# A change to a kernel

A Trainium2 kernel in raw Bass. Each change is traced through the code before it is run; then its result is given, and at the end why.

## The inputs

From the reference program:

~~~python
kernel_name = 'mk_decoder_preln_d1_seqx_r4_e7ee21'
~~~

The reference program's inputs, by name, type and shape:

~~~text
x: float32 [4, 1024, 256]
ctx_1024: float32 [4, 77, 256]
mask_BxSxS2_ik0: int32 [4, 1024, 77]
L0_attn_qkv_w: float32 [768, 256]
L0_attn_qkv_b: float32 [768]
L0_attn_out_w: float32 [256, 256]
L0_attn_out_b: float32 [256]
L0_xattn_Wq: float32 [256, 256]
L0_xattn_bq: float32 [256]
L0_xattn_Wk: float32 [256, 256]
L0_xattn_bk: float32 [256]
L0_xattn_Wv: float32 [256, 256]
L0_xattn_bv: float32 [256]
L0_xattn_Wo: float32 [256, 256]
L0_xattn_bo: float32 [256]
L0_ffn_index_b: int32 [512]
L0_ffn_index_t: int32 [512]
L0_ffn_sw1: float32 [128, 256]
L0_ffn_sb1: float32 [128]
L0_ffn_sw2: float32 [128, 256]
L0_ffn_sb2: float32 [128]
L0_ffn_sw3: float32 [256, 128]
L0_ffn_sb3: float32 [256]
L0_ffn_s_ln_g: float32 [128]
L0_ffn_s_ln_b: float32 [128]
L0_ffn_sg_w: float32 [1, 256]
L0_ffn_sg_b: float32 [1]
L0_ffn_eg_w: float32 [8, 256]
L0_ffn_eg_b: float32 [8]
L0_ffn_exp_bias: float32 [8]
L0_ffn_ew1: float32 [8, 128, 256]
L0_ffn_eb1: float32 [8, 128]
L0_ffn_ew2: float32 [8, 128, 256]
L0_ffn_eb2: float32 [8, 128]
L0_ffn_ew3: float32 [8, 256, 128]
L0_ffn_eb3: float32 [8, 256]
L0_ffn_sel_ln_g: float32 [128]
L0_ffn_sel_ln_b: float32 [128]
~~~

## The kernel

This version passes the check below. Parts that the changes do not touch are left out, as marked.

~~~python
from collections import namedtuple
from contextlib import ExitStack
import concourse.bass as bass
from concourse import mybir
F32 = mybir.dt.float32
BF16 = mybir.dt.bfloat16
I32 = mybir.dt.int32
U32 = mybir.dt.uint32
ALU = mybir.AluOpType
ACT = mybir.ActivationFunctionType
P = 128
NB, S, D = 4, 1024, 256
TPB = S // P
NT = NB * TPB
CH = D // P
NH, HD = 16, 16
HC = NH // CH
HV = HD + 1
RG = 4
KX = 77
HF = 128
NE = 8
MT = 512 // P
EPS = 1e-6
LN_EPS = 1e-5
FAR = 3e38
LOW = 1e30
XSCALE = 1.0 / 16.0
GT = 4
NG = NT // GT
GW = GT * P
AHEAD = 8
BLOCKS = (2, 3, 0, 1)
NS = NT + 5
NBLK = MT + NE - 1
NMG = -(-NBLK // GT)
LAST = NG + NMG - 1
def wait(eng, sem, value):
    if value > 0:
        eng.wait_ge(sem, value)
def decoder_block(nc, A):
    ctx = ExitStack()
    with ctx:
        def sb(name, shape, dt=F32):
            return ctx.enter_context(nc.sbuf_tensor(name, shape, dt))
        def sem(name):
            return ctx.enter_context(nc.semaphore(name))
        ident = sb("ident", [P, P])
        ident16 = sb("ident16", [P, P], BF16)
        causal = sb("causal", [P, P])
        own_wide = sb("own_wide", [P, HC * HV])
        head8 = sb("head8", [P, HC])
        parity = sb("parity", [P, 2])
        iota8 = sb("iota8", [P, NE])
        neg_half = sb("neg_half", [P, 4])
        mean128 = sb("mean128", [P, P])
        zero1 = sb("zero1", [P, 1])
        w_qkv = sb("w_qkv", [P, CH, 3 * D])
# ... lines 59 to 91 left out
        xmask = sb("xmask", [P, NT, KX], I32)
# ... lines 93 to 106 left out
        h1 = sb("h1", [P, 2, D])
        h1t = sb("h1t", [P, 3, CH, GW])
        arena = sb("arena", [P, 3, 4 * CH * GW])
        vp = sb("vp", [P, 3, NH // 2, 96])
        k_tok = sb("k_tok", [P, 2, D])
        state = sb("state", [P, 3, CH, 2, HD])
        den = sb("den", [P, NH])
        rden = sb("rden", [P, 2, NH])
        rdx = sb("rdx", [P, D])
        rden_t = sb("rden_t", [P, 2, D])
        s_t = sb("s_t", [P, RG, 4, P])
        attn_t = sb("attn_t", [P, 2, CH, P])
        h2 = sb("h2", [P, 2, D])
        h2t = sb("h2t", [P, 2, CH, P])
        sc = sb("sc", [P, 2, KX])
        mx = sb("mx", [P, 2])
        nmx = sb("nmx", [P, 2])
        prob = sb("prob", [P, 2, KX])
        psum_ = sb("psum_", [P, 2])
        rsum = sb("rsum", [P, 2])
        prob_t = sb("prob_t", [KX, 2, P])
        def kt(slot, ch):
            return arena[:, slot, ch * GW:(ch + 1) * GW]
        def qall(slot, ch):
            return arena[:, slot, (CH + ch) * GW:(CH + ch + 1) * GW]
        def qpar(slot, ch, par):
            k = 2 * CH + 2 * ch + par
            return arena[:, slot, k * GW:(k + 1) * GW]
        def ksum(slot, ch):
            return arena[:, 2, (CH * slot + ch) * GW:(CH * slot + ch + 1) * GW]
        def qkc(slot, ch):
            k = 2 * CH + CH * slot + ch
            return arena[:, 2, k * GW:(k + 1) * GW]
        prep_ = arena[:, 1, :]
        w_xk, w_xq, w_xv, w_xo = (prep_[:, n * CH * D:(n + 1) * CH * D].rearrange("p (c n) -> p c n", c=CH)
# ... lines 142 to 212 left out
        sbank = [ctx.enter_context(nc.psum_tensor(f"sbank{i}", [P, 512], F32)) for i in range(RG)]
        bank = [ctx.enter_context(nc.psum_tensor(f"bank{i}", [P, 512], F32)) for i in range(4)]
        ident_in, consts_in = sem("ident_in"), sem("consts_in")
        w_qkv_in, b_qkv_in, w_attn_in, w_x_in, w_ffn_in, w_moe_in = (
            sem(f"{n}_in") for n in ("w_qkv", "b_qkv", "w_attn", "w_x", "w_ffn", "w_moe"))
        x_in = [sem(f"x_in{g}") for g in range(NG)]
        mask_in = [sem(f"mask_in{g}") for g in range(2)]
        rows_stored = [sem(f"rows_stored{g}") for g in range(NG)]
        out_stored = sem("out_stored")
        (t1_done, qk_done, v_done, s_done, ktr_done, st_done, t2_done, sc_done, num_done, den_done, ptr_done,
         rdt_done, out_done, px_done, prep_pe, t3_done, x1_done, x12_done, ztr_done, y_done) = (
            sem(f"pe_{n}") for n in ("t1", "qk", "v", "s", "ktr", "st", "t2", "xscore", "num", "den", "ptr",
                                     "rdt", "out", "px", "prep", "t3", "x1", "x12", "ztr", "y"))
        (s_copied, h1_ready, h1t_ready, ktok_ready, qpar_ready, h2t_ready, exp_done, pt_ready, rdx_ready,
         rdt_ready, prep_act, h3_ready, h3t_ready, hx_ready, th_ready) = (
            sem(f"act_{n}") for n in ("s", "h1", "h1t", "ktok", "qpar", "h2t", "exp", "pt", "rdx", "rdt",
                                      "prep", "h3", "h3t", "hx", "th"))
        (x1_ready, x2_ready, stat_done, mv_ready, s_masked, qk_ready, qkc_ready, ksum_ready, state_ready,
         v_ready, max_done, nmx_ready, attn_ready, den_ready, rden_ready, rsum_done, xmask_ready, prep_dve,
         init_dve, first_stat, mv_first_ready, u_ready, z_ready, zstat_done, zmv_ready, out_ready) = (
            sem(f"dve_{n}") for n in ("x1", "x2", "stat", "mv", "s_masked", "qk", "qkc", "ksum", "state",
                                      "v", "max", "nmx", "attn", "den", "rden", "rsum", "xmask", "prep",
                                      "init", "first_stat", "mv_first", "u", "z", "zstat", "zmv", "out"))
        (init_pool, s_pooled, ve_ready, rr_ready, nr_ready, h2_ready, x_biased, xbias_ready,
         first_chain, zve_ready, zr_ready, x2_biased) = (
            sem(f"pool_{n}") for n in ("init", "s", "ve", "rr", "nr", "h2", "x_biased", "xbias",
                                       "first", "zve", "zr", "x2_biased"))
        (hgt_pe, logit_pe, be3_pe, wmean_pe, rank_pe, oht_pe, mxa_done, mztr_done, gbe_done) = (
# ... lines 241 to 260 left out
        rows = A["rows"].rearrange("n (a d) -> (n a) d", a=2)[0:NT * P, :]
# ... lines 262 to 268 left out
        def tok(t):
            return slice((t % GT) * P, (t % GT + 1) * P)
        def starts(t):
            return t % TPB == 0
        def is_tile(t):
            return 0 <= t < NT
        def is_group(n):
            return 0 <= n < NG
        def is_moe(n):
            return NG <= n <= LAST
        def blocks_of(k):
            return range(GT * k, min(GT * k + GT, NBLK))
        def updates(t):
            return t - t // TPB
        @block.sync
        def _(sp):
            def load(dst, src, done):
                sp.dma_start(dst, src).then_inc(done, 16)
            def wide(name, n=P):
                return A[name].partition_broadcast(n)
            def chunks(name):
                return A[name].rearrange("(c p) n -> p c n", p=P)
# ... lines 291 to 324 left out
            def store_out(g):
                sp.wait_ge(out_ready, GT * (g + 1))
                sp.dma_start(out_v[g], x[:, g * GT:(g + 1) * GT, :]).then_inc(out_stored, 16)
# ... lines 328 to 342 left out
        def _(pe):
            def transpose(dst, src):
                return pe.transpose(dst, src, ident[:, :])
            def tr_h1(t, dst):
                wait(pe, h1_ready, t + 1)
                for ch in range(CH):
                    mm = transpose(dst[:, ch * P:(ch + 1) * P], h1[:, t % 2, ch * P:(ch + 1) * P])
                mm.then_inc(t1_done, 1)
            def qk_block(g, blk, dst):
                wait(pe, h1t_ready, GT * (g + 1))
                cb = BLOCKS[blk]
                for ch in range(CH):
                    mm = pe.matmul(dst[:, :], w_qkv[:, ch, cb * P:(cb + 1) * P], h1t[:, g % 3, ch, :],
                                   start=(ch == 0), stop=(ch == CH - 1))
                mm.then_inc(qk_done, 1)
            def values(t):
                wait(pe, h1t_ready, t + 1)
                for ch in range(CH):
                    mm = pe.matmul(bank[0][:, 0:D], h1t[:, (t // GT) % 3, ch, tok(t)], w_qkv[:, ch, 2 * D:3 * D],
                                   start=(ch == 0), stop=(ch == CH - 1))
                mm.then_inc(v_done, 1)
            def scores(t):
                slot = (t // GT) % 2
                wait(pe, qk_ready, 4 * (t // GT) + 2)
                wait(pe, qpar_ready, 4 * (t // GT + 1))
                wait(pe, s_masked, 2 * t)
                wait(pe, s_copied, 2 * t)
                for ch in range(CH):
                    for par in range(2):
                        for r in range(RG):
                            rows = slice(32 * r, 32 * r + 32)
                            col = (2 * ch + par) * P
                            mm = pe.matmul(sbank[r][:, col:col + P], kt(slot, ch)[rows, tok(t)],
                                           qpar(slot, ch, par)[rows, tok(t)], start=True, stop=True)
                mm.then_inc(s_done, 1)
            def from_state(t):
                slot = (t // GT) % 2
                wait(pe, h1t_ready, min(t + 1 + AHEAD + 1, NT))
                wait(pe, x2_ready, t - 2)
                wait(pe, state_ready, 2 * updates(t - 1) + 2)
                for ch in range(CH):
                    for r in range(RG):
                        rows = slice(32 * r, 32 * r + 32)
                        pe.matmul(bank[3][rows, ch * P:(ch + 1) * P],
                                  state[rows, (t - 1) % 3, ch, :, :].rearrange("p s e -> p (s e)"),
                                  qall(slot, ch)[rows, tok(t)], start=(ch == 0), stop=False, skip_group_check=True)
            def numerators(t):
                wait(pe, h1t_ready, min(t + 1 + AHEAD + 1, NT))
                wait(pe, x2_ready, t - 2)
                first = starts(t)
                wait(pe, s_masked, 2 * t + 2)
                wait(pe, s_pooled, 2 * t + 2)
                wait(pe, v_ready, t + 1)
                for ch in range(CH):
                    for par in range(2):
# ... lines 398 to 404 left out
            def step(pe, i):
                K, M, B, F, V = i, i - 1, i - 3, i + AHEAD, i + 1
# ... lines 407 to 409 left out
                if is_tile(B):
                    wait(pe, h2_ready, B + 1)
                    wait(pe, pt_ready, B)
                    for ch in range(CH):
                        mm = transpose(bank[1][:, ch * P:(ch + 1) * P], h2[:, B % 2, ch * P:(ch + 1) * P])
                    mm.then_inc(t2_done, 1)
                if is_tile(F):
                    wait(pe, x2_ready, i - 3)
                    tr_h1(F, bank[3])
                if g < NG:
                    wait(pe, x1_ready, i - 1)
                    qk_block(g, i % GT, bank[0])
                if is_tile(K):
                    wait(pe, qk_ready, 4 * (K // GT) + 2)
                    if is_tile(B):
                        wait(pe, h2t_ready, B + 1)
                    for ch in range(CH):
                        mm = transpose(bank[1][:, ch * P:(ch + 1) * P], kt((K // GT) % 2, ch)[:, tok(K)])
                    mm.then_inc(ktr_done, 1)
                if is_tile(K):
                    wait(pe, qkc_ready, 2 * (K // GT) + 2)
                    wait(pe, rdt_ready, K)
                    for ch in range(CH):
                        mm = pe.matmul(bank[2][:, ch * HC:(ch + 1) * HC], qkc((K // GT) % 2, ch)[:, tok(K)], head8[:, :],
                                       start=(ch == 0), stop=(ch == CH - 1), skip_group_check=True)
                    mm.then_inc(den_done, 1)
                if is_tile(M) and not starts(M):
                    from_state(M)
                if is_tile(V):
                    wait(pe, qk_ready, min(4 * NG, 4 * g + i % GT + 1))
                    wait(pe, x1_ready, i - 1)
                    values(V)
                if is_tile(K) and (K + 1) % TPB:
                    wait(pe, ktok_ready, K + 1)
                    wait(pe, den_ready, K + 1)
                    wait(pe, v_ready, K + 1)
                    for ch in range(CH):
                        for r in range(RG):
# ... lines 448 to 453 left out
                if is_tile(B):
                    if is_tile(K):
                        wait(pe, ktok_ready, K + 1)
                    wait(pe, h2t_ready, B + 1)
                    off = (B // TPB) * KX
                    for ch in range(CH):
# ... lines 460 to 467 left out
                if is_tile(B):
                    wait(pe, exp_done, B + 1)
                    transpose(bank[1][0:KX, 0:P], prob[:, B % 2, :]).then_inc(ptr_done, 1)
                if is_tile(M):
                    wait(pe, attn_ready, M + 1)
                    if is_tile(V):
                        wait(pe, v_ready, V + 1)
                    for ch in range(CH):
                        mm = pe.matmul(bank[0][:, 0:D], attn_t[:, M % 2, ch, :], w_out[:, ch, :],
                                       start=(ch == 0), stop=(ch == CH - 1))
                    mm.then_inc(out_done, 1)
                if is_tile(K):
                    wait(pe, rdx_ready, K + 1)
                    wait(pe, state_ready, 2 * (updates(K) + ((K + 1) % TPB != 0)))
                    for ch in range(CH):
                        mm = transpose(bank[2][:, ch * P:(ch + 1) * P], rdx[:, ch * P:(ch + 1) * P])
                    mm.then_inc(rdt_done, 1)
                if is_tile(B):
                    wait(pe, pt_ready, B + 1)
                    if is_tile(M):
                        wait(pe, attn_ready, M + 1)
                    pe.matmul(bank[3][:, 0:D], prob_t[:, B % 2, :], w_value[0:KX, B // TPB, :], start=True, stop=True)\
                        .then_inc(px_done, 1)
                if i >= NT:
                    y_products(pe, i - NT - 2)
            def prep(pe):
                pe.wait_ge(w_x_in, 16 * 7)
                pe.wait_ge(qk_ready, 4)
                for n, (w, out) in enumerate(((w_xk, 0), (w_xv, 2))):
                    for fo in range(CH):
                        for ec in range(CH):
                            mm = pe.matmul(sbank[out + fo][:, 0:NB * KX], w[:, ec, fo * P:(fo + 1) * P],
                                           ctx_t[:, ec, :], start=(ec == 0), stop=(ec == CH - 1))
                        mm.then_inc(prep_pe, 1)
                for eo in range(CH):
                    pe.wait_ge(prep_act, 2)
                    for fc in range(CH):
                        mm = pe.matmul(sbank[eo][:, 0:NB * KX], w_xq[:, fc, eo * P:(eo + 1) * P],
                                       xk_t[:, fc, :], start=(fc == 0), stop=(fc == CH - 1))
                    mm.then_inc(prep_pe, 1)
                pe.wait_ge(prep_act, 4)
                pe.wait_ge(prep_dve, 1)
                for fc in range(CH):
                    mm = pe.matmul(sbank[2][:, 0:NB * KX], bq_wide[:, fc, :], xk_t[:, fc, :],
                                   start=(fc == 0), stop=(fc == CH - 1))
                mm.then_inc(prep_pe, 1)
                for pr in range(2):
                    if pr:
                        pe.wait_ge(prep_act, 5)
                    for i in range(2):
                        bt = 2 * pr + i
                        for fc in range(CH):
                            mm = pe.matmul(sbank[3 - 3 * pr][0:KX, i * D:(i + 1) * D], xv_t[:, fc, bt * KX:(bt + 1) * KX],
                                           w_xo[:, fc, :], start=(fc == 0), stop=(fc == CH - 1))
                    mm.then_inc(prep_pe, 1)
                pe.wait_ge(prep_act, 6)
                pe.wait_ge(prep_dve, 3)
                pe.matmul(sbank[1][:, 0:D], lnb_wide[:, :], w_3[:, :], start=True, stop=False, skip_group_check=True)
                pe.matmul(sbank[1][:, D:2 * D], mean128[:, :], w_3c[:, :], start=False, stop=True,
                          skip_group_check=True).then_inc(prep_pe, 1)
# ... lines 528 to 545 left out
            def gate_products(pe, n, expert=None):
                if is_group(n):
# ... lines 548 to 550 left out
                    for blk in range(2):
                        for ch in range(CH):
                            mm = pe.matmul(sbank[2 + blk][:, :], w_12[:, ch, blk * HF:(blk + 1) * HF], h3t[:, n % 2, ch, :],
                                           start=(ch == 0), stop=(ch == CH - 1))
                        mm.then_inc((x1_done, x12_done)[blk], 1)
                elif is_moe(n):
                    k = n - NG
                    wait(pe, h3t_ready, 2 * (n + 1))
                    wait(pe, th_ready, NG)
                    wait(pe, z_ready, NG)
                    wait(pe, mz_ready, 2 * k)
                    for j, b in enumerate(blocks_of(k)):
# ... lines 563 to 567 left out
                        if j == 1:
                            mm.then_inc(mxa_done, 1)
                    mm.then_inc(x12_done, 1)
            def z_features(pe, n):
                if is_moe(n):
                    k = n - NG
                    wait(pe, mz_ready, 2 * (k + 1))
                    wait(pe, zmv_ready, NT)
                    wait(pe, mzt_ready, k)
                    for j, b in enumerate(blocks_of(k)):
                        mm = transpose(bank[0][:, j * P:(j + 1) * P], m_z[:, j, :])
                    mm.then_inc(mztr_done, 1)
            def y_products(pe, n, expert=None):
                if is_group(n):
                    wait(pe, x1_ready, NT)
                    wait(pe, rdt_ready, NT)
                    wait(pe, pt_ready, NT)
                    wait(pe, z_ready, n + 1)
                    wait(pe, zmv_ready, GT * n)
                    for j in range(GT):
                        mm = transpose(bank[0][:, j * P:(j + 1) * P], z_t[:, n % 2, j * P:(j + 1) * P])
                    mm.then_inc(ztr_done, 1)
                    wait(pe, out_ready, GT * n)
                    for j in range(GT):
                        mm = pe.matmul(bank[1 + j // 2][:, (j % 2) * D:(j % 2 + 1) * D], z_t[:, n % 2, j * P:(j + 1) * P],
                                       w_3c[:, :], start=True, stop=True)
                        mm.then_inc(y_done, 1)
                elif is_moe(n):
                    k = n - NG
                    wait(pe, mzt_ready, k + 1)
                    wait(pe, out_ready, NT)
                    wait(pe, ys_ready, GT * k)
                    for j, b in enumerate(blocks_of(k)):
                        w = we_3[:, bass.ds(expert[b], 1), :].rearrange("p o n -> p (o n)")
                        mm = pe.matmul(bank[1 + j // 2][:, (j % 2) * D:(j % 2 + 1) * D], z_t[:, n % 2, j * P:(j + 1) * P],
                                       w, start=True, stop=True)
                        mm.then_inc(y_done, 1)
            def expert_bias(pe):
                pe.wait_ge(w_moe_in, 16 * 9)
                pe.wait_ge(cols_ready, 2)
                wait(pe, x2_ready, NT)
                for e in range(NE):
                    mm = pe.matmul(bank[3][0:NE, 0:D], lnb_cols[:, e, :], we_3[:, e, :], start=(e == 0),
                                   stop=(e == NE - 1))
                mm.then_inc(be3_pe, 1)
            def expert_means(pe, part):
                wait(pe, be3_ready, 1)
                wait(pe, w3e_ready, part)
                pe.matmul(bank[3][:, :], g_wide[:, :], we_3[:, 2 * part:2 * part + 2, :], start=True, stop=True)\
                    .then_inc(wmean_pe, 1)
            def route_features(pe, half):
                wait(pe, w3e_ready, 4)
                wait(pe, hg_ready, 2 * half + 2)
                wait(pe, hgt_ready, half)
                for j in range(2):
                    for ch in range(CH):
                        mm = transpose(bank[3][:, (2 * j + ch) * P:(2 * j + ch + 1) * P],
                                       hg[:, 2 * half + j, ch * P:(ch + 1) * P])
                mm.then_inc(hgt_pe, 1)
            def route_logits(pe):
                pe.wait_ge(hgt_ready, 2)
                for m in range(MT):
                    for ch in range(CH):
                        mm = pe.matmul(bank[3][:, m * 16:m * 16 + NE + 1], hgt[:, m, ch, :], w_gate[:, ch, :],
                                       start=(ch == 0), stop=(ch == CH - 1))
                mm.then_inc(logit_pe, 1)
# ... lines 634 to 646 left out
            def onehot_features(pe):
                pe.wait_ge(rank_read, 1)
                for m in range(MT):
                    mm = transpose(bank[3][0:NE, m * P:(m + 1) * P], onehot[:, m, :])
                mm.then_inc(oht_pe, 1)
            def gathered_bias(pe, half):
                pe.wait_ge(oht_ready, 1)
                wait(pe, ga_ready, 2 * half)
                for j in range(2):
                    mm = pe.matmul(bank[3][:, j * D:(j + 1) * D], onehot_t[:, 2 * half + j, :], be_3[:, :],
                                   start=True, stop=True)
                mm.then_inc(gbe_done, 1)
# ... lines 659 to 714 left out
        def _(act):
            def copy(dst, src):
                return act.activation(dst, src, ACT.Copy)
            def flat(t):
                return t.rearrange("p c n -> p (c n)")
            def norm_h1(t, mean_rstd, rstd):
                wait(act, t1_done, t - 1)
                act.activation(h1[:, t % 2, :], x[:, t, :], ACT.Identity, bias=mean_rstd, scale=rstd)\
                    .then_inc(h1_ready, 1)
            def evict_h1(t, src):
                wait(act, t1_done, t + 1)
                copy(h1t[:, (t // GT) % 3, :, tok(t)], src[:, 0:D].rearrange("p (c n) -> p c n", c=CH))\
                    .then_inc(h1t_ready, 1)
            def parities(g, ch):
                for par in range(2):
                    wait(act, qk_ready, 4 * g + 3 + ch)
                    wait(act, s_done, GT * (g - 1))
                    act.activation(qpar(g % 2, ch, par), qall(g % 2, ch), ACT.Identity, scale=parity[:, par:par + 1])\
                        .then_inc(qpar_ready, 1)
            def step(act, i):
                K, M, B, F = i, i - 1, i - 3, i + AHEAD
# ... lines 736 to 743 left out
                if is_tile(M):
                    for r in range(2):
                        wait(act, s_done, M + 1)
                        wait(act, num_done, M)
                        copy(flat(s_t[:, r, :, :]), sbank[r][:, :]).then_inc(s_copied, 1)
                if is_tile(B):
                    wait(act, t2_done, B + 1)
                    wait(act, sc_done, B - 1)
                    copy(flat(h2t[:, B % 2]), bank[1][:, 0:D]).then_inc(h2t_ready, 1)
                if i >= NT:
                    evict_features(i - NT)
                if is_tile(F):
                    evict_h1(F, bank[3])
                if is_tile(K):
                    wait(act, ktr_done, K + 1)
                    wait(act, st_done, updates(K - 1))
                    copy(k_tok[:, K % 2, :], bank[1][:, 0:D]).then_inc(ktok_ready, 1)
                if g < NG and blk >= 2:
                    parities(g, blk - 2)
                if is_tile(B):
                    wait(act, nmx_ready, B + 1)
                    wait(act, ptr_done, B - 1)
                    wait(act, rsum_done, B - 1)
                    act.activation(prob[:, B % 2, :], sc[:, B % 2, :], ACT.Exp, bias=nmx[:, B % 2:B % 2 + 1], scale=XSCALE,
                                   accum_out=psum_[:, B % 2:B % 2 + 1]).then_inc(exp_done, 1)
                    wait(act, ptr_done, B + 1)
                    wait(act, px_done, B - 1)
                    copy(prob_t[:, B % 2, :], bank[1][0:KX, 0:P]).then_inc(pt_ready, 1)
                if is_tile(K):
                    wait(act, rden_ready, K + 1)
                    wait(act, rdt_done, K)
                    copy(rdx[:, :].rearrange("p (h e) -> p h e", e=HD),
                         rden[:, K % 2, :].unsqueeze(2).to_broadcast([P, NH, HD])).then_inc(rdx_ready, 1)
                    wait(act, rdt_done, K + 1)
                    wait(act, attn_ready, K - 1)
                    copy(rden_t[:, K % 2, :], bank[2][:, 0:D]).then_inc(rdt_ready, 1)
                if i == NT - 2:
                    norm_h3(0)
                if i >= NT:
                    norm_h3(i - NT + 1)
                    gates(i - NT - 1)
            def prep(act):
                act.wait_ge(w_x_in, 16 * 7)
                for n, (dst, i) in enumerate(((xk_t, 1), (xv_t, 2))):
                    for fo in range(CH):
                        act.wait_ge(prep_pe, 2 * n + fo + 1)
                        act.activation(dst[:, fo, :], sbank[2 * n + fo][:, 0:NB * KX], ACT.Identity,
                                       bias=b_xqkv[:, i, fo:fo + 1]).then_inc(prep_act, 1)
                for eo in range(CH):
                    act.wait_ge(prep_pe, 5 + eo)
                    copy(w_score[:, eo, :], sbank[eo][:, 0:NB * KX]).then_inc(prep_act, 1)
                act.wait_ge(prep_pe, 7)
                copy(c_score[:, :], sbank[2][:, 0:NB * KX]).then_inc(prep_act, 1)
            def norm_h3(G):
                if not is_group(G):
                    return
                for j in range(2):
                    t = GT * G + j
                    s = t + 4
                    wait(act, nr_ready, s + 1)
                    wait(act, v_done, NT - GT)
                    wait(act, t3_done, G)
                    wait(act, x2_ready, t + 1)
                    act.activation(h3[:, j, :], x[:, t, :], ACT.Identity, bias=nr[:, s, 2:3], scale=rr[:, s, 2:3])\
                        .then_inc(h3_ready, 1)
            def evict_features(n):
                if is_group(n) or is_moe(n):
                    size = P * (GT if is_group(n) else len(blocks_of(n - NG)))
                    for ch in range(CH):
                        wait(act, t3_done, n + 1)
                        wait(act, x12_done, n - 1)
                        copy(h3t[:, n % 2, ch, 0:size], sbank[ch][:, 0:size]).then_inc(h3t_ready, 1)
# ... lines 816 to 835 left out
            def evict_z(n):
                if is_moe(n):
                    k = n - NG
                    size = P * len(blocks_of(k))
                    wait(act, mztr_done, k + 1)
                    wait(act, y_done, GT * (n - 1))
                    copy(z_t[:, n % 2, 0:size], bank[0][:, 0:size]).then_inc(mzt_ready, 1)
            def evict_routed(half):
                act.wait_ge(hgt_pe, half + 1)
                copy(hgt[:, 2 * half:2 * half + 2, :, :].rearrange("p m c n -> p (m c n)"), bank[3][:, :])\
                    .then_inc(hgt_ready, 1)
# ... lines 847 to 884 left out
        def _(dve):
            def heads(t):
                return t.rearrange("p (a s e) -> p a s e", s=2, e=HD)
            def qk_evict(n, src):
                g, blk = n // 4, n % 4
                wait(dve, qk_done, n + 1)
                wait(dve, s_done, GT * (g - 1))
                wait(dve, num_done, GT * (g - 2))
                cb = BLOCKS[blk]
                dst = kt(g % 2, blk) if blk < 2 else qall(g % 2, blk - 2)
                dve.tensor_scalar(dst, src[:, :], b_qk[:, cb:cb + 1], EPS, ALU.add, ALU.max).then_inc(qk_ready, 1)
            def v_evict(t):
                wait(dve, v_done, t + 1)
                wait(dve, num_done, t - 2)
                v_of = vp[:, t % 3].rearrange("p a (s e) -> p a s e", s=2)[:, :, :, 0:HD]
                dve.tensor_tensor(v_of, heads(bank[0][:, 0:D]), heads(b_v[:, :]), ALU.add).then_inc(v_ready, 1)
            def sum_keys(g, ch):
                wait(dve, qk_ready, 4 * g + ch + 1)
                wait(dve, ksum_ready, 2 * g + ch - 1)
                wait(dve, qkc_ready, 2 * g - 2)
                before = 0.0 if g % 2 == 0 else ksum((g - 1) % 2, ch)[:, GW - 1:GW]
                dve.tensor_tensor_scan(ksum(g % 2, ch), kt(g % 2, ch), zero1[:, 0:1].to_broadcast([P, GW]), before,
                                       ALU.add, ALU.add).then_inc(ksum_ready, 1)
            def by_queries(g, ch):
                wait(dve, qk_ready, 4 * g + 3 + ch)
                wait(dve, ksum_ready, 2 * g + ch + 1)
                wait(dve, den_done, GT * (g - 1))
                dve.tensor_tensor(qkc(g % 2, ch), ksum(g % 2, ch), qall(g % 2, ch), ALU.mult).then_inc(qkc_ready, 1)
# ... lines 913 to 927 left out
            def step(dve, i):
# ... lines 929 to 967 left out
                if i % GT == 0 and i // GT < NG:
                    G = i // GT
                    wait(dve, xbias_ready, G - 1)
                    wait(dve, max_done, GT * (G - 1))
                    dve.tensor_scalar(xbias[:, G % 2, :, :], xmask[:, GT * G:GT * (G + 1), :], 0, -FAR,
                                      ALU.is_equal, ALU.mult).then_inc(xmask_ready, 1)
                if g < NG:
                    qk_evict(4 * g + i % GT, bank[0])
                if is_tile(K):
                    wait(dve, den_done, K + 1)
                    wait(dve, rden_ready, K)
                    dve.tensor_scalar(den[:, :], bank[2][:, 0:NH], EPS, None, ALU.max).then_inc(den_ready, 1)
                if is_tile(V):
                    v_evict(V)
                if is_tile(K):
                    wait(dve, den_ready, K + 1)
                    wait(dve, rdx_ready, K - 1)
                    dve.reciprocal(rden[:, K % 2, :], den[:, :]).then_inc(rden_ready, 1)
                if is_tile(B):
                    dve.wait_ge(init_pool, 1)
                    dve.wait_ge(sc_done, B + 1)
                    wait(dve, exp_done, B - 1)
                    dve.wait_ge(xbias_ready, B // GT + 1)
                    dve.tensor_tensor_reduce(sc[:, B % 2, :], bank[1][:, 0:KX], xbias[:, (B // GT) % 2, B % GT, :], 1.0, -LOW,
                                             ALU.add, ALU.max, mx[:, B % 2:B % 2 + 1]).then_inc(max_done, 1)
                if is_tile(K) and (K + 1) % TPB:
                    new_state(K)
                if is_tile(B):
                    wait(dve, max_done, B + 1)
                    dve.tensor_scalar(nmx[:, B % 2:B % 2 + 1], mx[:, B % 2:B % 2 + 1], -XSCALE, None, ALU.mult)\
                        .then_inc(nmx_ready, 1)
                if is_tile(M):
                    wait(dve, num_done, M + 1)
                    wait(dve, rdt_ready, M + 1)
                    wait(dve, out_done, M - 1)
                    dve.tensor_tensor(attn_t[:, M % 2, :, :].rearrange("p c n -> p (c n)"), bank[3][:, 0:D],
                                      rden_t[:, M % 2, :], ALU.mult).then_inc(attn_ready, 1)
                if is_tile(B):
                    wait(dve, exp_done, B + 1)
                    dve.reciprocal(rsum[:, B % 2:B % 2 + 1], psum_[:, B % 2:B % 2 + 1]).then_inc(rsum_done, 1)
                if i >= NT:
                    if i == NT + 1:
                        expert_constants()
                    at(i - NT - 1)
                if g < NG:
                    if i % GT in (1, 2):
                        sum_keys(g, i % GT - 1)
                    if i % GT == 3:
                        for ch in range(CH):
                            by_queries(g, ch)
            def prep(dve):
                dve.wait_ge(w_x_in, 16 * 7)
                dve.tensor_copy(bq_wide[:, :, :], b_xqkv[:, 0, :].unsqueeze(2).to_broadcast([P, CH, P]))\
                    .then_inc(prep_dve, 1)
                dve.wait_ge(w_ffn_in, 16 * 7)
                dve.tensor_copy(lnb_wide[:, :], ln_b[:, 0:1].to_broadcast([P, P])).then_inc(prep_dve, 1)
                dve.tensor_scalar(hb_1[:, :], b_12[:, 0:1], 0.5, None, ALU.mult)
                dve.tensor_scalar(w_3c[:, :], w_3[:, :], ln_g[:, 0:1], None, ALU.mult).then_inc(prep_dve, 1)
                for pr in range(2):
                    dve.wait_ge(prep_pe, 8 + pr)
                    for i in range(2):
                        last = dve.tensor_tensor(w_value[:, 2 * pr + i, :], sbank[3 - 3 * pr][0:KX, i * D:(i + 1) * D],
                                                 b_xo[:, :], ALU.add)
                    last.then_inc(prep_dve, 1)
                dve.wait_ge(prep_pe, 10)
                dve.tensor_tensor(y_bias[:, :], sbank[1][:, 0:D], b_3[:, :], ALU.add)
                dve.tensor_tensor(w_3c[:, :], w_3c[:, :], sbank[1][:, D:2 * D], ALU.subtract).then_inc(prep_dve, 1)
# ... lines 1035 to 1084 left out
            def z_variance(n):
                if is_group(n):
                    for j in range(GT):
                        wait(dve, ztr_done, n + 1)
                        wait(dve, zmv_ready, GT * n)
                        dve.bn_stats(z_stats[:, j, :], bank[0][:, j * P:(j + 1) * P]).then_inc(zstat_done, 1)
                    for j in range(GT):
                        wait(dve, zstat_done, GT * n + j + 1)
                        wait(dve, zve_ready, n)
                        dve.bn_aggr(z_mv[:, j, :], z_stats[:, j, :]).then_inc(zmv_ready, 1)
            def at(q):
                y_evict(q - 2)
                gated(q)
                z_variance(q - 1)
# ... lines 1099 to 1113 left out
            def expert_bias():
                dve.wait_ge(be3_pe, 1)
                dve.tensor_tensor(be_3[:, :], bank[3][0:NE, 0:D], be_3[:, :], ALU.add).then_inc(be3_ready, 1)
            def expert_weights(part):
                dve.wait_ge(wmean_pe, part + 1)
                own = we_3[:, 2 * part:2 * part + 2, :].rearrange("p e n -> p (e n)")
                dve.scalar_tensor_tensor(out=own, in0=own, scalar=ln_g[:, 1:2], in1=bank[3][:, :],
                                         op0=ALU.mult, op1=ALU.subtract).then_inc(w3e_ready, 1)
            def gathered_stats():
                dve.wait_ge(gathered, 16 * MT)
                for m in range(MT):
                    dve.bn_stats(g_stats[:, m, :], g_x2[:, m, :]).then_inc(g_stat, 1)
                for m in range(MT):
                    dve.wait_ge(g_stat, m + 1)
                    dve.bn_aggr(g_mv[:, m, :], g_stats[:, m, :]).then_inc(g_agg, 1)
            def add_gate_bias():
                dve.wait_ge(logit_pe, 1)
                logits = bank[3][:, 0:MT * 16].rearrange("p (m n) -> p m n", m=MT)[:, :, 0:NE + 1]
                dve.tensor_tensor(logit[:, :, :], logits, b_gate[:, :].unsqueeze(1).to_broadcast([P, MT, NE + 1]),
                                  ALU.add).then_inc(logit_ready, 1)
            links = [0]
            def then_wait(ins):
                links[0] += 1
                ins.then_inc(gate_chain, 1)
                dve.wait_ge(gate_chain, links[0])
# ... lines 1139 to 1184 left out
            def weigh():
                then_wait(dve.tensor_tensor(oh_score[:, :, :], onehot[:, :, :], score[:, :, 0:NE], ALU.mult))
                then_wait(dve.tensor_copy(pair[:, :, 0], score[:, :, NE]))
                then_wait(dve.tensor_reduce(pair[:, :, 1], oh_score[:, :, :], mybir.AxisListType.X, ALU.add))
                then_wait(dve.tensor_reduce(pair_max[:, :], pair[:, :, :], mybir.AxisListType.X, ALU.max))
                dve.tensor_tensor(pair_d[:, :, :], pair[:, :, :], pair_max[:, :].unsqueeze(2).to_broadcast([P, MT, 2]),
                                  ALU.subtract).then_inc(pair_ready, 1)
            def weights():
                dve.wait_ge(pair_exp, 1)
                then_wait(dve.tensor_reduce(pair_sum[:, :], pair_e[:, :, :], mybir.AxisListType.X, ALU.add))
                then_wait(dve.reciprocal(pair_r[:, :], pair_sum[:, :]))
                then_wait(dve.tensor_tensor(mix[:, :, :], pair_e[:, :, :],
                                            pair_r[:, :].unsqueeze(2).to_broadcast([P, MT, 2]), ALU.mult))
                then_wait(dve.tensor_scalar(one_less[:, :], mix[:, :, 0], -1.0, 1.0, ALU.mult, ALU.add))
                for m in range(MT):
                    last = dve.tensor_scalar(g_a[:, m, :], g_x2[:, m, :], one_less[:, m:m + 1], None, ALU.mult)
                then_wait(last)
            def add_expert_bias(half):
                dve.wait_ge(gbe_done, half + 1)
                for j in range(2):
                    m = 2 * half + j
                    dve.scalar_tensor_tensor(out=g_a[:, m, :], in0=bank[3][:, j * D:(j + 1) * D], scalar=mix[:, m, 1:2],
                                             in1=g_a[:, m, :], op0=ALU.mult, op1=ALU.add).then_inc(ga_ready, 1)
            def add_shared(m):
                dve.wait_ge(gathered_out, 16 * MT)
                dve.wait_ge(ga_ready, m + 1)
                dve.scalar_tensor_tensor(out=g_a[:, m, :], in0=g_of[:, m, :], scalar=mix[:, m, 0:1], in1=g_a[:, m, :],
                                         op0=ALU.mult, op1=ALU.add).then_inc(gb_ready, 1)
            def add_expert(m):
                dve.wait_ge(gathered_ys[m], 16)
                dve.wait_ge(gb_ready, m + 1)
                dve.scalar_tensor_tensor(out=g_out[:, m, :], in0=g_ys[:, m, :], scalar=mix[:, m, 1:2], in1=g_a[:, m, :],
                                         op0=ALU.mult, op1=ALU.add).then_inc(gout_ready, 1)
            def first_stats_of(lo, hi):
                for t in range(lo, hi):
                    dve.wait_ge(x_in[t // GT], 16)
                    dve.bn_stats(first_stats[:, t, :], x[:, t, :]).then_inc(first_stat, 1)
                for t in range(lo, hi):
                    dve.wait_ge(first_stat, t + 1)
                    dve.bn_aggr(mv_first[:, t, :], first_stats[:, t, :]).then_inc(mv_first_ready, 1)
            first_stats_of(0, GT)
            dve.wait_ge(b_qkv_in, 16 * 2)
            dve.tensor_scalar(b_qk[:, :], b_qk[:, :], EPS, None, ALU.add).then_inc(init_dve, 1)
            first_stats_of(GT, AHEAD)
            dve.wait_ge(init_dve, 1)
# ... lines 1230 to 1235 left out
            for ch in range(CH):
                by_queries(0, ch)
            first_stats_of(AHEAD, AHEAD + 1)
            dve.wait_ge(consts_in, 16 * 4)
            dve.wait_ge(ident_in, 16)
            dve.tensor_copy(ident16[:, :], ident[:, :]).then_inc(init_dve, 1)
            dve.tensor_copy(head8[:, :], own_wide[:, :].rearrange("p (h v) -> p h v", h=HC)[:, :, HD])\
                .then_inc(init_dve, 1)
            prep(dve)
            dve.wait_ge(mask_in[0], 16)
            dve.wait_ge(mask_in[1], 16)
            for i in range(NT + 4):
                step(dve, i)
# ... lines 1249 to 1279 left out
        def _(pool):
# ... lines 1281 to 1295 left out
            def step(pool, i):
# ... lines 1297 to 1319 left out
                if i % GT == 0 and i // GT < NG:
                    G = i // GT
# ... lines 1322 to 1328 left out
            def norm_h3(G):
                if not is_group(G):
                    return
                for j in range(2, GT):
                    t = GT * G + j
                    s = t + 4
                    wait(pool, v_done, NT - GT)
                    wait(pool, nr_ready, s + 1)
                    wait(pool, t3_done, G)
                    wait(pool, x2_ready, t + 1)
                    pool.tensor_scalar(h3[:, j, :], x[:, t, :], nm[:, s, 2:3], rr[:, s, 2:3], ALU.add, ALU.mult)\
                        .then_inc(h3_pooled, 1)
            def at(q):
# ... lines 1342 to 1349 left out
                if is_group(q - 1):
                    G = q - 1
# ... lines 1352 to 1366 left out
            def gather(m, dst, src, index, done):
                pool.indirect_dma_start(out=dst[:, m, :], out_offset=None, in_=src,
                                        in_offset=bass.IndirectOffsetOnAxis(index[:, m:m + 1], 0)).then_inc(done, 16)
            def normalize_gathered():
                pool.wait_ge(g_agg, MT)
                pool.tensor_scalar(g_var[:, :], g_mv[:, :, 1], LN_EPS, 1.0, ALU.add, ALU.mult).then_inc(g_ve, 1)
                pool.tensor_scalar(g_nm[:, :], g_mv[:, :, 0], -1.0, 1.0, ALU.mult, ALU.mult).then_inc(g_ve, 1)
                pool.wait_ge(g_ve, 2)
                pool.tensor_tensor(g_rstd[:, :], g_var[:, :], neg_half[:, 0:MT], ALU.pow).then_inc(g_nr, 1)
                pool.wait_ge(g_nr, 1)
                for m in range(MT):
                    pool.tensor_scalar(hg[:, m, :], g_x2[:, m, :], g_nm[:, m:m + 1], g_rstd[:, m:m + 1], ALU.add, ALU.mult)\
                        .then_inc(hg_ready, 1)
# ... lines 1380 to 1430 left out
def kernel(**inputs):
# ... lines 1432 to 1437 left out
    both = lambda n, axis=1: np.concatenate([a[n + "1"], a[n + "2"]], axis=axis)
    arrays = {
# ... lines 1440 to 1472 left out
        "iota8": np.tile(np.arange(NE, dtype=np.float32), (P, 1)),
# ... lines 1474 to 1476 left out
    A = {k: nc.dram_tensor(f"in_{k}", v.shape, mybir.dt.from_np(v.dtype), kind="ExternalInput").ap()
         for k, v in arrays.items()}
    A["rows"] = nc.dram_tensor("rows", (NB * S, 2 * D), F32, kind="Internal").ap()
    A["out"] = nc.dram_tensor("out_0", (NB * S, D), F32, kind="ExternalOutput").ap()
# ... lines 1481 to 1484 left out
~~~

## The check

Each version is built for the chip and then run in the instruction-level simulator with its race detector on. The run must end, and the outputs must be finite and agree with the reference within bounds. A version can fail by a data race, a semaphore race, a deadlock, NaN or inf, wrong values, a read of memory that it has not written, or a refusal by the build. The simulator fills memory that was never written with NaN and refuses most reads of bytes that still belong to an earlier tile. The race detector takes semaphore waits and drains, with what follows from them, as order. Queue order serves between TensorE's matmuls and transposes, except in the row-tile case below; on another engine it does not order a compute instruction's write after an earlier compute instruction's read, whatever the distance. It also counts as data races, when nothing orders them, two engines on one PSUM bank and 32-partition quadrant, reads included; two matmuls from different row tiles of one tiling mode into one bank and quadrant; and two Pool instructions in which different Q7 cores both read or both write the same 16 partitions, the cores being counted from each operand's start partition. A wait on an engine's compute instruction covers its earlier compute instructions. Most reads of SBUF or PSUM bytes last written under another tensor's name are refused, padding included.

## Change 1, to the kernel above

~~~diff
--- before.py
+++ after.py
@@ -49,7 +49,7 @@
         ident16 = sb("ident16", [P, P], BF16)
         causal = sb("causal", [P, P])
         own_wide = sb("own_wide", [P, HC * HV])
-        head8 = sb("head8", [P, HC])
+        same_head = sb("same_head", [P, P])
         parity = sb("parity", [P, 2])
         iota8 = sb("iota8", [P, NE])
         neg_half = sb("neg_half", [P, 4])
@@ -110,9 +110,6 @@
         vp = sb("vp", [P, 3, NH // 2, 96])
         k_tok = sb("k_tok", [P, 2, D])
         state = sb("state", [P, 3, CH, 2, HD])
-        den = sb("den", [P, NH])
-        rden = sb("rden", [P, 2, NH])
-        rdx = sb("rdx", [P, D])
         rden_t = sb("rden_t", [P, 2, D])
         s_t = sb("s_t", [P, RG, 4, P])
         attn_t = sb("attn_t", [P, 2, CH, P])
@@ -132,6 +129,9 @@
         def qpar(slot, ch, par):
             k = 2 * CH + 2 * ch + par
             return arena[:, slot, k * GW:(k + 1) * GW]
+        def qpair(slot, ch):
+            k = 2 * CH + 2 * ch
+            return arena[:, slot, k * GW:(k + 2) * GW].rearrange("p (s n) -> p s n", s=2)
         def ksum(slot, ch):
             return arena[:, 2, (CH * slot + ch) * GW:(CH * slot + ch + 1) * GW]
         def qkc(slot, ch):
@@ -220,18 +220,18 @@
         rows_stored = [sem(f"rows_stored{g}") for g in range(NG)]
         out_stored = sem("out_stored")
         (t1_done, qk_done, v_done, s_done, ktr_done, st_done, t2_done, sc_done, num_done, den_done, ptr_done,
-         rdt_done, out_done, px_done, prep_pe, t3_done, x1_done, x12_done, ztr_done, y_done) = (
+         out_done, px_done, prep_pe, t3_done, x1_done, x12_done, ztr_done, y_done) = (
             sem(f"pe_{n}") for n in ("t1", "qk", "v", "s", "ktr", "st", "t2", "xscore", "num", "den", "ptr",
-                                     "rdt", "out", "px", "prep", "t3", "x1", "x12", "ztr", "y"))
-        (s_copied, h1_ready, h1t_ready, ktok_ready, qpar_ready, h2t_ready, exp_done, pt_ready, rdx_ready,
-         rdt_ready, prep_act, h3_ready, h3t_ready, hx_ready, th_ready) = (
-            sem(f"act_{n}") for n in ("s", "h1", "h1t", "ktok", "qpar", "h2t", "exp", "pt", "rdx", "rdt",
+                                     "out", "px", "prep", "t3", "x1", "x12", "ztr", "y"))
+        (s_copied, h1_ready, h1t_ready, ktok_ready, qpar_ready, h2t_ready, exp_done, pt_ready,
+         prep_act, h3_ready, h3t_ready, hx_ready, th_ready) = (
+            sem(f"act_{n}") for n in ("s", "h1", "h1t", "ktok", "qpar", "h2t", "exp", "pt",
                                       "prep", "h3", "h3t", "hx", "th"))
         (x1_ready, x2_ready, stat_done, mv_ready, s_masked, qk_ready, qkc_ready, ksum_ready, state_ready,
-         v_ready, max_done, nmx_ready, attn_ready, den_ready, rden_ready, rsum_done, xmask_ready, prep_dve,
+         v_ready, max_done, nmx_ready, attn_ready, den_ready, rsum_done, xmask_ready, prep_dve,
          init_dve, first_stat, mv_first_ready, u_ready, z_ready, zstat_done, zmv_ready, out_ready) = (
             sem(f"dve_{n}") for n in ("x1", "x2", "stat", "mv", "s_masked", "qk", "qkc", "ksum", "state",
-                                      "v", "max", "nmx", "attn", "den", "rden", "rsum", "xmask", "prep",
+                                      "v", "max", "nmx", "attn", "den", "rsum", "xmask", "prep",
                                       "init", "first_stat", "mv_first", "u", "z", "zstat", "zmv", "out"))
         (init_pool, s_pooled, ve_ready, rr_ready, nr_ready, h2_ready, x_biased, xbias_ready,
          first_chain, zve_ready, zr_ready, x2_biased) = (
@@ -368,12 +368,11 @@
                 wait(pe, s_masked, 2 * t)
                 wait(pe, s_copied, 2 * t)
                 for ch in range(CH):
-                    for par in range(2):
-                        for r in range(RG):
-                            rows = slice(32 * r, 32 * r + 32)
-                            col = (2 * ch + par) * P
-                            mm = pe.matmul(sbank[r][:, col:col + P], kt(slot, ch)[rows, tok(t)],
-                                           qpar(slot, ch, par)[rows, tok(t)], start=True, stop=True)
+                    for r in range(RG):
+                        rows = slice(32 * r, 32 * r + 32)
+                        both = sbank[r][:, 2 * ch * P:2 * (ch + 1) * P].rearrange("p (s n) -> p s n", s=2)
+                        mm = pe.matmul(both, kt(slot, ch)[rows, tok(t)], qpair(slot, ch)[rows, :, tok(t)],
+                                       start=True, stop=True)
                 mm.then_inc(s_done, 1)
             def from_state(t):
                 slot = (t // GT) % 2
@@ -428,10 +427,11 @@
                     mm.then_inc(ktr_done, 1)
                 if is_tile(K):
                     wait(pe, qkc_ready, 2 * (K // GT) + 2)
-                    wait(pe, rdt_ready, K)
+                    wait(pe, den_ready, K)
+                    wait(pe, state_ready, 2 * updates(K))
                     for ch in range(CH):
-                        mm = pe.matmul(bank[2][:, ch * HC:(ch + 1) * HC], qkc((K // GT) % 2, ch)[:, tok(K)], head8[:, :],
-                                       start=(ch == 0), stop=(ch == CH - 1), skip_group_check=True)
+                        mm = pe.matmul(bank[2][:, ch * P:(ch + 1) * P], same_head[:, :], qkc((K // GT) % 2, ch)[:, tok(K)],
+                                       start=True, stop=True, skip_group_check=True)
                     mm.then_inc(den_done, 1)
                 if is_tile(M) and not starts(M):
                     from_state(M)
@@ -476,12 +476,6 @@
                         mm = pe.matmul(bank[0][:, 0:D], attn_t[:, M % 2, ch, :], w_out[:, ch, :],
                                        start=(ch == 0), stop=(ch == CH - 1))
                     mm.then_inc(out_done, 1)
-                if is_tile(K):
-                    wait(pe, rdx_ready, K + 1)
-                    wait(pe, state_ready, 2 * (updates(K) + ((K + 1) % TPB != 0)))
-                    for ch in range(CH):
-                        mm = transpose(bank[2][:, ch * P:(ch + 1) * P], rdx[:, ch * P:(ch + 1) * P])
-                    mm.then_inc(rdt_done, 1)
                 if is_tile(B):
                     wait(pe, pt_ready, B + 1)
                     if is_tile(M):
@@ -580,7 +574,7 @@
             def y_products(pe, n, expert=None):
                 if is_group(n):
                     wait(pe, x1_ready, NT)
-                    wait(pe, rdt_ready, NT)
+                    wait(pe, den_ready, NT)
                     wait(pe, pt_ready, NT)
                     wait(pe, z_ready, n + 1)
                     wait(pe, zmv_ready, GT * n)
@@ -769,14 +763,6 @@
                     wait(act, ptr_done, B + 1)
                     wait(act, px_done, B - 1)
                     copy(prob_t[:, B % 2, :], bank[1][0:KX, 0:P]).then_inc(pt_ready, 1)
-                if is_tile(K):
-                    wait(act, rden_ready, K + 1)
-                    wait(act, rdt_done, K)
-                    copy(rdx[:, :].rearrange("p (h e) -> p h e", e=HD),
-                         rden[:, K % 2, :].unsqueeze(2).to_broadcast([P, NH, HD])).then_inc(rdx_ready, 1)
-                    wait(act, rdt_done, K + 1)
-                    wait(act, attn_ready, K - 1)
-                    copy(rden_t[:, K % 2, :], bank[2][:, 0:D]).then_inc(rdt_ready, 1)
                 if i == NT - 2:
                     norm_h3(0)
                 if i >= NT:
@@ -975,14 +961,10 @@
                     qk_evict(4 * g + i % GT, bank[0])
                 if is_tile(K):
                     wait(dve, den_done, K + 1)
-                    wait(dve, rden_ready, K)
-                    dve.tensor_scalar(den[:, :], bank[2][:, 0:NH], EPS, None, ALU.max).then_inc(den_ready, 1)
+                    wait(dve, attn_ready, K - 1)
+                    dve.reciprocal(rden_t[:, K % 2, :], bank[2][:, 0:D]).then_inc(den_ready, 1)
                 if is_tile(V):
                     v_evict(V)
-                if is_tile(K):
-                    wait(dve, den_ready, K + 1)
-                    wait(dve, rdx_ready, K - 1)
-                    dve.reciprocal(rden[:, K % 2, :], den[:, :]).then_inc(rden_ready, 1)
                 if is_tile(B):
                     dve.wait_ge(init_pool, 1)
                     dve.wait_ge(sc_done, B + 1)
@@ -998,10 +980,11 @@
                         .then_inc(nmx_ready, 1)
                 if is_tile(M):
                     wait(dve, num_done, M + 1)
-                    wait(dve, rdt_ready, M + 1)
+                    wait(dve, den_ready, M + 1)
                     wait(dve, out_done, M - 1)
-                    dve.tensor_tensor(attn_t[:, M % 2, :, :].rearrange("p c n -> p (c n)"), bank[3][:, 0:D],
-                                      rden_t[:, M % 2, :], ALU.mult).then_inc(attn_ready, 1)
+                    dve.scalar_tensor_tensor(out=attn_t[:, M % 2, :, :].rearrange("p c n -> p (c n)"),
+                                             in0=rden_t[:, M % 2, :], scalar=1.0 / EPS, in1=bank[3][:, 0:D],
+                                             op0=ALU.min, op1=ALU.mult).then_inc(attn_ready, 1)
                 if is_tile(B):
                     wait(dve, exp_done, B + 1)
                     dve.reciprocal(rsum[:, B % 2:B % 2 + 1], psum_[:, B % 2:B % 2 + 1]).then_inc(rsum_done, 1)
@@ -1239,7 +1222,8 @@
             dve.wait_ge(consts_in, 16 * 4)
             dve.wait_ge(ident_in, 16)
             dve.tensor_copy(ident16[:, :], ident[:, :]).then_inc(init_dve, 1)
-            dve.tensor_copy(head8[:, :], own_wide[:, :].rearrange("p (h v) -> p h v", h=HC)[:, :, HD])\
+            own = own_wide[:, :].rearrange("p (h v) -> p h v", h=HC)[:, :, HD:HV]
+            dve.tensor_copy(same_head[:, :].rearrange("p (h e) -> p h e", e=HD), own.to_broadcast([P, HC, HD]))\
                 .then_inc(init_dve, 1)
             prep(dve)
             dve.wait_ge(mask_in[0], 16)
~~~

### Trace

1. The diff, in order.
 - `head8` [P, 8] becomes `same_head` [P, 128]. `den`, `rden` and `rdx` go.
 - `qpair(slot, ch)` is a new view of two adjacent arena pieces.
 - `rdt_done`, `rdx_ready`, `rdt_ready` and `rden_ready` go.
 - `scores`: one matmul per (ch, r) covers both parities, into `sbank[r]`.
 - Denominators: `bank[2]` columns 0:256, lhsT `same_head`, rhs `qkc`, with new waits. The PE transpose of `rdx` goes.
 - `y_products` waits on `den_ready`.
 - ACT loses its two copies.
 - DVE takes the reciprocal straight from `bank[2]` into `rden_t`, and the multiply gains a min with 1/EPS.
 - `same_head` is filled from `own_wide`.

2. Does the merged score product compute the same? `qpar(slot, ch, par)` starts at piece 4+2ch+par, each piece 512 columns. `qpair` covers 4+2ch and 5+2ch, viewed as [p, 2, 512]. Slicing `[rows, :, tok(t)]` gives [32, 2, 128]. For ch=1, the old columns were 256 (par 0) and 384 (par 1); the new output is 256:512 viewed as [128, 2, 128], the same places. N is 256, one bank. Each r has its own bank, so no two row tiles meet in one. The second ch's `start=True` clears bits, not the data of columns 0:256, which are finished. The waits for `qpar_ready` 4(g+1) and `s_masked`/`s_copied` 2t are untouched. Equal.

3. Does the new denominator have the right layout? `same_head[k, h*16+e]` is the head indicator at column 16 of each 17-wide group, which `head8` held before. The output at (partition 16h+e, token n) is the sum over k in head h of `qkc[k, n]`. The old path had tokens on partitions with 16 heads, spread each over e, and transposed to [h*16+e, token] per chunk. Both chunks land at columns ch*128, as in the old `rden_t`. Each output is a complete K=128 product, so both `start=True` are right, and the second clears only bits. The layouts agree.

4. Who writes `same_head` first? DVE copies `own[P, 8, 1]` broadcast to [P, 8, 16] over all 128 columns, after `consts_in` 64, with the same `init_dve` increment that `head8` had. The PE's wait on it is in unshown lines, but the increment's count and place are unchanged. All 128 columns are written.

5. `bank[2]` ownership. Per step: den(K), the state product, then formerly the transpose. The state product waits `den_ready, K + 1`, now raised by the reciprocal that reads `bank[2]`. The DVE `new_state` (partly left out) raises `state_ready`, two per update, judging by the old waits. The new den(K) waits `den_ready, K` and `state_ready, 2 * updates(K)`.
 - K=0: both zero.
 - K=1: `den_ready` 1, `updates(1)`=1, so 2: state product 0 has been read.
 - K=7: `updates(7)`=7, so 14: tiles 0..6.
 - K=8: `updates(8)`=7, still 14, as tile 7 has no update; `den_ready` 8 covers the reciprocal of tile 7.
 - K=31: `updates`=28, so 56; tiles 7, 15, 23 have none, and 31-3=28.
 No PE write overlaps a DVE read in that bank. ACT no longer touches it in this loop. The first user at K=0 had no effective old wait either (`rdt_ready, 0`), and writes the same quadrants as before, so earlier users are ordered by the same remaining waits.

6. `rden_t` reuse. The reciprocal for K writes slot K%2 and waits `attn_ready, K - 1`, covering the multiply of tile K-2, the slot's last reader. K=2 waits 1; K=31 waits 30, raised in step 30 (M=29). The reader waits `den_ready, M + 1` for the same-engine read after write. The Trainium skill's VectorE page says the drain alone does not make that safe; this semaphore does. Closed both ways.

7. Can it deadlock? In step i, PE den(K) needs DVE's step i-1 reciprocal and state. DVE's reciprocal needs den(K) and the multiply of step i-1. The state product needs this reciprocal. The multiply in step i needs num(M) and `den_ready` M+1, raised a step before. All arrows point back. `y_products` waits `den_ready` 32, and 32 are raised.

8. Operand legality. The reciprocal reads one PSUM operand and writes SBUF fp32. `scalar_tensor_tensor` has in0 in SBUF and in1 in PSUM, a single PSUM tensor input, with an immediate scalar. Both are allowed.

9. Does the clamp agree, and can inf arise? `qk_evict` ends in a max with EPS, so q and k are at least 1e-6; over 16 channels den is at least 1.6e-11. Its reciprocal is finite. min(1/den, 1e6) equals 1/max(den, 1e-6) up to rounding. The order (in0 min scalar) mult in1 clamps the reciprocal, as needed.

10. Waits that went with removed blocks. PE lost `rdx_ready` and `rdt_ready`, hence knowledge that ACT had finished the previous step. Does any PE write lean on that?
 - `bank[1]`: t2 waits `pt_ready, B`. ktr waits `h2t_ready` when B is a tile. At i=1 and 2, with no B, the earlier reader is ACT's `k_tok` copy; the state product of step i-1 waited `ktok_ready` i. At K=7, without a state product, the cross-score block waits `ktok_ready` 8.
 - `bank[3]`: from_state and numerators wait `h1t_ready` up to F+1 and `x2_ready, t - 2`; tr_h1 waits `x2_ready, i - 3`, covering px of tile i-4.
 - `bank[0]` is read by DVE only.

11. ACT lost `rden_ready`, `rdt_done` and `attn_ready`. Its writes: `k_tok` waits `st_done, updates(K - 1)`; K=9 asks 7, all updates to tile 7. No state product reads tile 7, but ktr_done 10 follows PE's `ktok_ready` 8, ordering the two writes. `h2t` waits `sc_done, B - 1`; `prob` waits `ptr_done` and `rsum_done`; `prob_t` waits `px_done`; `s_t` waits `num_done, M`; qpar waits `s_done`; `h1` waits `t1_done`. Each buffer has its own guard.

12. DVE lost `rdt_ready` and `rdx_ready`, both waits on ACT. `sc` waits `exp_done, B - 1`, which also covers `mx` and `nmx`. `rsum` at B follows exp(B), which waits `nmx_ready, B + 1`, raised by DVE after its read of `rsum` for tile B-2 in the step before, so tile B-2 is covered. `vp` waits `num_done, t - 2`. qall and kt wait `s_done` and `num_done`; DVE's own reads in `by_queries` are covered through `den_done`.

13. Forecast. Memory use shrinks. The riskiest new access is the den(K) write over 256 columns of `bank[2]`, closed by `wait(pe, den_ready, K)` with `wait(pe, state_ready, 2 * updates(K))`. A residual doubt is an unshown line that leaned on ACT's removed waits. A pass is expected.

Verdict before the run: it passes the check (chance of passing: 87 in 100).

### Result

The version failed with a data race.

~~~text
PsumBankConflict: PSUM bank conflict (core 0): PE WRITE(bank0) and the earlier DVE READ(bank0) both use PSUM bank 4, partitions 0-31, and nothing orders them: the earlier instruction is DVE instruction #46 and engine PE is only synchronized with DVE instructions through #45.
Prior Instruction I-5030 : DVE TensorTensor wait:S[pe_v]>=2 out=[dt.float32@vp_set+768:[[2304, 128], [48, 16], [1, 16]]] in=[dt.float32@bank0_set:[[512, 128], [1, 256]], dt.float32@b_v_set:[[256, 128], [1, 256]]] op=AluOpType.add  update:S[dve_v]++1
Current Instruction I-310 :  PE Matmult wait:S[act_h1t]>=8 out=[dt.float32@bank0_set:[[512, 128], [1, 512]]] in=[dt.float32@h1t_set+1024:[[3072, 128], [1, 512]], dt.float32@w_qkv_set+384:[[1536, 128], [1, 128]]] start_tensor_calc=True stop_tensor_calc=False tile_size=(128, 128) tile_position=(0, 0) 
~~~

## Trying a fix

The message sets a PE write to `bank0` against the earlier DVE read, instruction #46. Its `pe_v`>=2 marks `v_evict(1)`, run in step 0. The PE side, with `act_h1t`>=8, `h1t` offset 1024 and `w_qkv` offset 384, is `qk_block` with g=1 and blk 1, in step 1. Its guard `wait(pe, x1_ready, i - 1)` asks 0 there. Step 0 has no M, so the output product's `wait(pe, v_ready, V + 1)` is skipped; the state product asks only `v_ready` 1. Formerly `rdx_ready` 1 followed `rden_ready` 1, a reciprocal placed after `v_evict`. The change removed that wait, and the new reciprocal precedes `v_evict`. Step 10 dismissed `bank[0]` as read by DVE only. A repair can give the PE `v_ready` i+1 before this write; the wait belongs beside the write.

~~~diff
--- before.py
+++ after.py
@@ -418,4 +418,5 @@
                 if g < NG:
                     wait(pe, x1_ready, i - 1)
+                    wait(pe, v_ready, i + 1)
                     qk_block(g, i % GT, bank[0])
                 if is_tile(K):
~~~

In step 1 the new wait asks 2, the increment of `v_evict(1)`, which DVE raises in step 0 from values already computed. From step 2 on the output product had waited for the same count. In step 0 it asks 1; `v_evict(0)` must precede that bank write anyway, so no cycle is likely. `bank[1]`, `bank[2]` and `bank[3]` keep printed guards. The remaining risk is a left-out line on ACT or Pool that leaned on the removed waits. Chance of passing: 82 in 100.

The patched version passed the check.

The run confirms that the added wait orders the bank write of `qk_block` in step 1 after the DVE read of step 0; the patched version was not run on a chip. The patch cures the fault and keeps the whole change. It takes away only the overlap of `qk_block` in step 1 with `v_evict(1)`, which was the fault, since from step 2 the count was already covered. That `v_evict(0)` comes early enough rested on left-out lines. The printed lines show no second place to mend.

## Why change 1 failed

The deciding rule is in the Trainium skill's PSUM page: a TensorE write meeting a VectorE read in one bank and quadrant is a hardware error with wrong data. Before the change, the last PE block of step 0 also waited for `state_ready` 2, from `new_state(0)`, issued after `v_evict(V)`; that count is now asked only after the next `qk_block`. A chip is exposed too; whether the two overlap in time was not run.

The trace in hindsight. Step 10 went wrong. It asked the right question and closed `bank[0]` with "`bank[0]` is read by DVE only." A single reading engine gives no order against PE writes. It also described the lost waits as knowledge about ACT only, although `rdx_ready` carried DVE progress past `v_evict(V)`, and the old `state_ready` wait did so directly. The sentence is false as well: `evict_z` has ACT copy from `bank[0]`.

Running step 0 by hand would have shown it: after `values(1)` fills `bank[0]`, no wait on its eviction runs before the next write there. At i=2 the nested wait had run in step 1 with value 3, so only the passage from step 0 to step 1 is open.

Step 5 noted the moved waits for `bank[2]` but not what else they covered. Its `state_ready` counts, the `attn_ready` counts of step 6 and the `st_done` count of step 11 stand on recount.

To carry over. When a block or a wait is removed, or an increment is moved earlier in its engine's queue, list every earlier instruction the old wait covered, across other engines and banks. Then check the first trip, where `is_tile` guards switch the remaining waits off.
